# A change to a kernel

A Trainium2 kernel in raw Bass. Each change is traced through the code before it is run; then its result is given, and at the end why.

## The inputs

The reference program's inputs, by name, type and shape:

~~~text
x: float32 [6250, 64]
src: int32 [206250]
dst: int32 [206250]
edge_type_65: int32 [206250]
L0_gnn_W1: float32 [65, 64, 64]
L0_gnn_Wl1: float32 [64, 64]
L0_gnn_W2: float32 [65, 64, 64]
L0_gnn_Wl2: float32 [64, 64]
L1_gnn_W: float32 [8, 64, 64]
L1_gnn_a: float32 [8, 128, 1]
L1_gnn_merge_kernel: float32 [512, 64]
~~~

## The kernel

This version passes the check below. Parts that the changes do not touch are left out, as marked.

~~~python
import struct
from contextlib import ExitStack
import concourse.bass as bass
from concourse import mybir
ALU = mybir.AluOpType
ACT = mybir.ActivationFunctionType
AX = mybir.AxisListType
F32 = mybir.dt.float32
BF16 = mybir.dt.bfloat16
I32 = mybir.dt.int32
P = 128
N, E, D, R, H = 6250, 206250, 64, 65, 8
NB = -(-N // P)
U = 16
# ... lines 15 to 17 left out
NH = 13
CB = NH * P
FULL = E // P
REST = E - FULL * P
GROUPS = (range(0, 8), range(8, NH))
SPLIT = 19
LOW = 19 * P
END_NODE = 6354
TOP = 1 << 18
assert CB * P >= E + NB * P and FULL + 1 + NB <= CB
TC = 352
TH = 6
TB = 4
FW = D + H
RW = FW + 1
PARTS = 3
HP = PARTS * H
WIN = 16
NW = -(-N // WIN)
NZ = 392
# ... lines 38 to 49 stand in the diff
        body(0)
        with eng.Fori(1, n) as i:
            body(i)
    return run
def pipelined(eng, n, per, lag, first=1):
    def run(body):
        for i in range(first):
            body(i, range(per))
        with eng.Fori(first, n) as i:
            body(i, range(per))
        body(n, range(lag))
    return run
def there(i, u, per, n):
    return not isinstance(i, int) or 0 <= i * per + u < n
# ... lines 64 to 72 left out
def wait(eng, s, n):
    if not (isinstance(n, int) and n <= 0):
        eng.wait_ge(s, n)
C_ID, C_TRI, C_ONE, C_IOTA, C_IOB, C_W = 0, 128, 256, 384, 512, 512 + 50
C_SIGN = C_W + 1
C_LANE = C_SIGN + 1
C_FILL = C_LANE + 1
# ... lines 80 to 87 stand in the diff
END_CODE = struct.unpack("f", struct.pack("I", code_of(END_NODE, R)))[0]
def gnn_program(nc, x, src, dst, typ, W1, Wl1, W2, Wl2, W, a, merge, consts, out):
    with ExitStack() as ctx:
        def sb(name, shape, dt):
            return ctx.enter_context(nc.sbuf_tensor(name, shape, dt))
        def sem(name):
            return ctx.enter_context(nc.semaphore(name))
        table = nc.dram_tensor("message_table", [NB * P * R, D], F32, kind=DBG).ap()
        edge_rows = nc.dram_tensor("tile_edge_rows", [6, CB], F32, kind=DBG).ap()
        first_nodes = nc.dram_tensor("first_nodes", [1, CB], F32, kind=DBG).ap()
        node_rows = nc.dram_tensor("node_rows", [NB * P, RW], F32, kind=DBG).ap()
        source_parts = nc.dram_tensor("source_parts", [NB * P, HP], BF16, kind=DBG).ap()
        cst = sb("cst", [P, C_T], F32)
        xh = sb("xh", [P, 2 * NB * D], F32)
        x2w = sb("x2w", [P, NB * RW], F32)
        rowplan = sb("rowplan", [P, NI + 256], I32)
        wbuf = sb("wbuf", [P, (R + 1) * D], F32)
# ... lines 105 to 107 left out
        smalli = sb("smalli", [P, 4, NB + 1], I32)
        tick = sb("tick", [1, 4], F32)
        stat = sb("stat", [P, 4, 2 * NG], F32)
        idxr = sb("idxr", [P, U], I32)
        ring = sb("ring", [P, RB * RW], F32)
# ... lines 113 to 115 left out
        identb = sb("identb", [P, P], BF16)
        onesb = sb("onesb", [P, P], BF16)
        AW = NZ * ZW
        arena = sb("arena", [P, AW], F32)
        xs = xh[:, 0:NB * D].rearrange("p (b f) -> p b f", f=D)
        hs = xh[:, NB * D:2 * NB * D].rearrange("p (b f) -> p b f", f=D)
        x2 = x2w.rearrange("p (b f) -> p b f", f=RW)
# ... lines 123 to 127 left out
        binrow = rowplan[0:1, 0:CB]
        at_bin, at_tile, at_slot = (rowplan[32 * k:32 * k + 1, 0:NI] for k in (1, 2, 3))
        at_landed = rowplan[64:65, NI:NI + NK]
        at_need = rowplan[32:33, NI:NI + NT // GB]
        payr = ring[:, 0:U * RW].rearrange("p (u f) -> p u f", f=RW)
        step_no = ring[:, U * RW:U * RW + NI]
# ... lines 134 to 140 stand in the diff
        sco = wbuf[:, a0 + 256:a0 + 512].rearrange("p (k u h) -> p k u h", k=4, h=H)
        att = wbuf[:, a0 + 512:a0 + 768].rearrange("p (k u h) -> p k u h", k=4, h=H)
# ... lines 143 to 149 stand in the diff
        zn = [ring[:, 512 + 1024 * k:1536 + 1024 * k] for k in range(2)]
        znT = [ohw[:, 1024 * k:1024 + 1024 * k] for k in range(2)]
        res = xh[:, 0:NG * 2 * D].rearrange("p (g f) -> p g f", f=D)
        ps = ctx.enter_context(nc.psum_tensor("ps", [P, 8 * 512], F32))
        ident = cst[:, C_ID:C_ID + P]
        tri = cst[:, C_TRI:C_TRI + P]
        ones = cst[:, C_ONE:C_ONE + P]
        iota = cst[:, C_IOTA:C_IOTA + P]
        iotab = cst[:, C_IOB:C_IOB + NB + 1]
        wones = cst[:, C_W:C_W + 1]
        edge_lo, edge_no, edge_off = (cst[:, C_EDGE + 4 * k:C_EDGE + 4 * k + 4] for k in range(3))
        def bank(n, w=512, parts=P):
            return ps[0:parts, 512 * n:512 * n + w]
        off = [0]
        def carve(words):
            a0 = off[0]
            off[0] += words
            assert off[0] <= AW, off[0]
            return arena[:, a0:a0 + words]
        stage = [carve(TH * TC) for _ in range(2)]
        idx1 = carve(CB).bitcast(I32)
        lo_f = carve(CB)
        norm = carve(CB)
        work_a, work_b = (carve(CB) for _ in range(2))
        rows_x, rows_y, cols_x, cols_y, type_words, element = (carve(CB) for _ in range(6))
        bin_of = carve(CB // 2).bitcast(BF16)
        dst_i, src_i, typ_i = (t.bitcast(I32) for t in (cols_x, cols_y, type_words))
        in_bin = rows_y[:, 0:CB // 2].bitcast(BF16)
        tile_no, tile_mask = norm, lo_f
        by_rows, by_cols = (rows_x, rows_y), (cols_x, cols_y)
        ends, edges, back = x2w[:, 1024:1024 + 4 * NH], x2w[0:NH, 0:4 * P], x2w[0:NH, 4 * P:6 * P]
        first_key, last_key = element[0:1, :], ohw[0:1, 0:CB]
        head_max, later_max = ring[0:1, U * RW:U * RW + CB + 1], cols_x[0:1, :]
        is_head = rows_y[0:1, :]
# ... lines 184 to 190 stand in the diff
        edges_loaded = sem("edges_loaded")
        tile_numbers_loaded = sem("tile_numbers_loaded")
        rows_sorted = sem("rows_sorted")
# ... lines 194 to 222 left out
        first_nodes_ready = sem("first_nodes_ready")
        first_nodes_stored = sem("first_nodes_stored")
        first_nodes_spread = sem("first_nodes_spread")
        step_masks_ready = sem("step_masks_ready")
# ... lines 227 to 232 stand in the diff
        sums_zeroed = [sem(f"sums_zeroed{k}") for k in range(3)]
        layer1_out = sem("layer1_out")
        x1_ready = sem("x1_ready")
# ... lines 236 to 251 left out
        parts_loaded = sem("parts_loaded")
# ... lines 253 to 255 left out
        windows_made = sem("windows_made")
        windows_turned = sem("windows_turned")
        windows_back = sem("windows_back")
        sources_picked = sem("sources_picked")
        scores_ready = sem("scores_ready")
        att_ready = sem("att_ready")
        weights_made = sem("weights_made")
        batch_summed = sem("batch_summed")
        sums_added = sem("sums_added")
        sum_steps = sem("sum_steps")
        score_steps = sem("score_steps")
# ... lines 267 to 278 left out
        NJ = CB // U
# ... lines 280 to 286 left out
        def emptied(k, l):
            return k // TB + 2 * TH // TB * NB * l
        def store_table(sp, l):
            tv = table.rearrange("(b p r) f -> b p (r f)", p=P, r=R)
            @passes(sp, NB)
            def _(b):
                for h in range(2):
                    w = TH * TC - (D if h else 0)
                    k = h * TH + TH - 1
                    wait(sp, bank_emptied[k % TB], b * (2 * TH // TB) + (emptied(k, l) + 1))
                    sp.dma_start(tv[bass.ds(b, 1), :, h * TH * TC:h * TH * TC + w].rearrange("b p c -> (b p) c"),
# ... lines 298 to 301 left out
        def take_rows(act, l, rows, b):
            wait(act, rows_turned, b + l * NB)
            nc.scalar.copy(xr.rearrange("p (q f) -> p q f", q=2), rows[:, bass.ds(b, 1), :].to_broadcast([P, 2, D])).then_inc(rows_in, 1)
        def take_turned(act, l, b, buf):
            wait(act, rows_turned, b + (l * NB + 1))
            nc.scalar.copy(xrT[:, buf, :], bank(4, P)).then_inc(rows_turned_back, 1)
        def empty_half(act, l, rows, b, buf, h, ahead):
# ... lines 309 to 311 left out
            for c in range(TH):
                k = h * TH + c
                wait(act, table_product, b * 2 * TH + (k + 1 + l * 2 * TH * NB))
# ... lines 315 to 329 left out
        def multiply_half(pe, l, b, buf, h, ahead):
            if h == 0:
                wait(pe, rows_turned_back, b + (l * NB + 1))
            for c in range(TH):
                k = h * TH + c
                wait(pe, bank_emptied[k % TB], b * (2 * TH // TB) + emptied(k, l))
                q = slice(c % 2 * D, c % 2 * D + D)
                pe.matmul(bank(k % TB, TC), xrT[q, buf, :], wbuf[q, k * TC:k * TC + TC], start=True, stop=True).then_inc(table_product, 1)
# ... lines 338 to 349 left out
        def sources(m):
# ... lines 351 to 357 left out
            slots, parity = {
# ... lines 359 to 382 left out
        def take_blocks(act, m, l=0):
            for j, chunk in enumerate(chunks(m % 2)):
# ... lines 385 to 387 left out
                nc.scalar.copy(landing(m, l)[:, chunk[0] * P:chunk[0] * P + w], bank(5 + n % 3, w)).then_inc(blocks_back, 1)
        def tile_values(eng, row, i, h, most):
            return row_values(eng, row, i * U + h * HALF, HALF, most)
        def row_values(eng, row, first, n, most):
            return nc.values_load_multi_w_load_instructions(
                row[0:1, bass.ds(first, n)], engines=[eng.engine], min_val=0, max_val=most,
                skip_runtime_bounds_check_because="the chip counts at most NB - 1 bins before any tile")[1]
        def load_indices(act, l):
            @passes(act, NJ)
            def _(i):
                for h in range(2):
                    wait(act, used[h], i + l * NJ)
                    nc.scalar.copy(idxr[:, h * HALF:(h + 1) * HALF], idx1[:, bass.ds(i * U + h * HALF, HALF)]).then_inc(ready[h], 1)
        def gather_rows(pool, l):
            @passes(pool, NJ)
            def _(i):
                for h in range(2):
# ... lines 405 to 407 left out
                    for k in range(h * HALF, (h + 1) * HALF):
                        nc.gpsimd.indirect_dma_start(
                            payr[:, k, 0:D], None, table, bass.IndirectOffsetOnAxis(ap=idxr[:, k:k + 1], axis=0),
                        ).then_inc(slot[k], 16)
        def sum_messages(pe, l):
            @passes(pe, NJ)
            def _(i):
                for h in range(2):
                    wait(pe, weighed[h], i + (l * NJ + 1))
                    at = tile_values(pe, binrow, i, h, NB - 1)
                    for k in range(h * HALF, (h + 1) * HALF):
                        wait(pe, slot[k], i * 16 + 16 * (GATHERED[l] + 1))
                        ins = pe.matmul(ps[:, bass.ds(at[k - h * HALF] * D, D)], ohr[:, k, :], payr[:, k, 0:D],
                                        start=False, stop=False, skip_group_check=True)
                    ins.then_inc(used[h], 1)
        def weighted_onehots(dve, l):
            @passes(dve, NJ)
            def _(i):
                for h in range(2):
                    wait(dve, used[h], i + l * NJ)
                    for k in range(h * HALF, (h + 1) * HALF):
                        ins = nc.vector.tensor_scalar(ohr[:, k, :], iota, lo_f[:, bass.ds(i * U + k, 1)],
                                                      norm[:, bass.ds(i * U + k, 1)], ALU.is_equal, ALU.mult)
                    ins.then_inc(weighed[h], 1)
        def bin_sizes(pe):
# ... lines 433 to 438 left out
            wd = CB // 4
            pe.wait_ge(tile_masks, 1)
            for j in range(4):
                if j:
# ... lines 443 to 448 stand in the diff
                skip_runtime_bounds_check_because="the plan on the chip holds no other numbers")[1]
        def picked(k):
            return bank(2 + k % 2, GB * HP)
# ... lines 452 to 455 left out
        def _(sp):
# ... lines 457 to 459 left out
            sp.dma_start(cst[:, :], consts[:, 0:C_T]).then_inc(constants_loaded, 16)
            sp.dma_start(tile_no, consts[:, C_T:C_T + CB]).then_inc(tile_numbers_loaded, 16)
# ... lines 462 to 465 left out
            w4 = [wbuf[q * D:q * D + D, :].rearrange("d (r h) -> d r h", h=D) for q in range(2)]
            for q in range(2):
                sp.dma_start(w4[q][:, 0:R, :], W1.rearrange("r d h -> d r h")).then_inc(weights1_loaded, 16)
                sp.dma_start(w4[q][:, R, :], Wl1).then_inc(weights1_loaded, 16)
# ... lines 470 to 478 left out
            for q in range(2):
                sp.dma_start(w4[q][:, 0:R, :], W2.rearrange("r d h -> d r h")).then_inc(weights2_loaded, 16)
                sp.dma_start(w4[q][:, R, :], Wl2).then_inc(weights2_loaded, 16)
# ... lines 482 to 485 left out
            sp.dma_start(step_no, consts[:, C_T:C_T + NI]).then_inc(steps_loaded, 16)
            store_table(sp, 1)
            sp.wait_ge(alpha_copied, NB)
# ... lines 489 to 495 stand in the diff
            rows = node_rows[0:(NG - 1) * 2 * P, :].rearrange("(g q r n) f -> q n g r f", q=8, r=2, n=WIN)
            rest = node_rows[(NG - 1) * 2 * P:NB * P, :].rearrange("(q r n) f -> q n r f", r=2, n=WIN)
            xv = x2w[:, 0:NG * 2 * D].rearrange("p (g r f) -> p g r f", r=2, f=D)
            for q in range(8):
                for r in range(2):
                    sp.dma_start(xv[q * WIN:q * WIN + WIN, 0:NG - 1, r, :], rows[q, :, :, r, 0:D]).then_inc(residual_loaded, 16)
            for q in range(4):
                sp.dma_start(xv[q * WIN:q * WIN + WIN, NG - 1, :, :], rest[q, :, :, 0:D]).then_inc(residual_loaded, 16)
            @passes(sp, NT // U)
# ... lines 505 to 509 left out
            full = out[0:(NG - 1) * 2 * P, :].rearrange("(g q r n) f -> q r n g f", q=8, r=2, n=WIN)
            for q in range(8):
                for r in range(2):
                    sp.dma_start(full[q, r], rv[q * WIN:q * WIN + WIN, 0:NG - 1, r, :]).then_inc(result_stored, 16)
            left = N - (NG - 1) * 2 * P
            for q in range(4):
                for r in range(2):
                    n0 = (NG - 1) * 2 * P + (q * 2 + r) * WIN
                    n1 = min(n0 + WIN, N)
                    if n1 > n0:
                        sp.dma_start(out[n0:n1, :], rv[q * WIN:q * WIN + n1 - n0, NG - 1, r, :]).then_inc(result_stored, 16)
            sp.wait_ge(result_stored, 16 * (16 + -(-left // WIN)))
        @block.scalar
        def _(act):
            act.wait_ge(pads_written, 1)
# ... lines 525 to 531 stand in the diff
            empty(act, 0, xs, 0, BEFORE)
            for m in range(WEIGHTS):
                take_blocks(act, m)
                empty(act, 0, xs, BEFORE + m, BEFORE + m + 1)
            act.wait_ge(tile_edges_turned, 1)
            nc.scalar.copy(edges, bank(6, 4 * P, NH)).then_inc(tile_edges_copied, 1)
# ... lines 538 to 542 left out
            for a, row in enumerate((first_key, last_key, head_max[:, 0:CB], later_max)):
# ... lines 544 to 547 left out
            act.dma_start(edge_rows[5:6, :], head_max[:, 1:CB + 1]).then_inc(run_ends_stored, 16)
# ... lines 549 to 558 left out
            take_turned(act, 1, 0, 0)
            empty(act, 1, hs, 0, BEFORE2)
            for m in range(WEIGHTS):
# ... lines 562 to 575 stand in the diff
            nc.scalar.activation(stat[:, 2, 0:NB], stat[:, 1, 0:NB], ACT.Sqrt).then_inc(deviation_ready[0], 1)
            act.wait_ge(x1_ready, 1)
            @pipelined(act, NB, 1, 1, first=2)
            def _(b, us):
                wait(act, alpha_rows_turned, b)
                if there(b, 0, 1, NB):
                    nc.scalar.copy(xr[:, 0:D], x2[:, bass.ds(b, 1), 0:D].rearrange("p b f -> p (b f)")).then_inc(alpha_rows_in, 1)
# ... lines 583 to 600 stand in the diff
                wait(act, merged_product, g - 1)
                act.wait_ge(means_turned, g + 1)
                for q in range(0, n, 4):
                    ins = nc.scalar.copy(znT[g % 2].rearrange("p (h q n) -> p q n h", h=H, q=8)[:, q:q + 4, :, :],
# ... lines 605 to 609 left out
        def _(pe):
# ... lines 611 to 622 left out
            for a in range(4):
                ins = pe.transpose(bank(6)[0:NH, a * P:a * P + P], ends[:, a * NH:a * NH + NH], ident)
# ... lines 625 to 627 left out
            for a in range(2):
                ins = pe.transpose(bank(7)[:, a * 16:a * 16 + NH], back[:, a * P:a * P + P], ident[0:NH, 0:NH])
# ... lines 630 to 649 left out
            for m in range(WEIGHTS):
                turn_blocks(pe, m, 1)
                multiply(pe, 1, BEFORE2 + m, BEFORE2 + m + 1)
# ... lines 653 to 666 stand in the diff
            pe.wait_ge(sums_zeroed[1], 1)
            sum_messages(pe, 1)
            pe.wait_ge(merge_copied, 1)
            @pipelined(pe, NB, 1, 1, first=2)
            def _(b, us):
                wait(pe, alpha_rows_back, b)
                if there(b, 0, 1, NB):
                    wait(pe, alpha_rows_in, b + 1)
                    pe.transpose(bank(6, P), xr[:, :], ident).then_inc(alpha_rows_turned, 1)
                if there(b, -1, 1, NB):
# ... lines 677 to 705 stand in the diff
                        ins.then_inc(sources_picked, 1)
            for g in range(NG + 1):
                if g < NG:
# ... lines 709 to 713 left out
                if g:
                    a = g - 1
                    n = NJG[a] * WIN
# ... lines 717 to 722 left out
        def _(dve):
            links = [0]
            def link(ins):
                links[0] += 1
                ins.then_inc(v, 1)
                dve.wait_ge(v, links[0])
            V = nc.vector
            V.memset(dst_i[:, FULL:CB], END_NODE)
            V.memset(src_i[:, FULL:CB], 0)
            V.memset(xr[:, :], 0.0)
            V.memset(tick[:, :], 0.0)
            V.memset(typ_i[:, FULL:CB], R).then_inc(pads_written, 1)
# ... lines 735 to 739 left out
            link(V.tensor_scalar(rows_x.bitcast(I32), dst_i, 7, None, ALU.arith_shift_right))
            link(V.tensor_copy(bin_of, rows_x.bitcast(I32)))
            dve.wait_ge(constants_loaded, 16)
            link(V.tensor_tensor(small[:, 11, :], tri[:, 0:NB + 1], ident[:, 0:NB + 1], ALU.add))
            def count_bin(b, before):
                wait(dve, v, b + before)
                V.tensor_scalar(in_bin, bin_of, iotab[:, bass.ds(b, 1)], 0.0, ALU.is_equal, ALU.add,
                                accum_out=small[:, 0, bass.ds(b, 1)]).then_inc(v, 1)
            def place_tiles():
# ... lines 749 to 752 left out
                link(V.tensor_scalar(smalli[0:NB + 1, 3, 0:1], smalli[0:NB + 1, 2, 0:1], 7, None, ALU.arith_shift_right))
# ... lines 754 to 756 left out
                wd = CB // 4
                V.tensor_scalar(tile_mask[0:NB, :], tile_no[0:NB, :], small[0:NB, 7, 0:1], None, ALU.is_ge).then_inc(tile_masks, 1)
                for j in range(4):
                    dve.wait_ge(tile_row, j + 1)
                    V.tensor_copy(binrow[:, j * wd:j * wd + wd], bank(7)[0:1, 0:wd]).then_inc(tile_row_copied, 1)
            before = links[0]
# ... lines 763 to 765 left out
            links[0] += NB + 1
            dve.wait_ge(v, links[0])
            V.memset(stat[:, 1, 0:1], 0.0).then_inc(bins_counted, 1)
            code = code_rows = rows_y.bitcast(I32)
            def node_bits(node):
                link(V.tensor_scalar(rows_x, node, LOW - 0.5, None, ALU.subtract))
                link(V.scalar_tensor_tensor(rows_y, rows_x, -1.0, rows_x, ALU.mult, ALU.max))
# ... lines 773 to 775 left out
            dve.wait_ge(edges_loaded, 80)
# ... lines 777 to 788 left out
            def both(lo, hi):
# ... lines 790 to 792 left out
                dve.wait_ge(v, links[0])
# ... lines 794 to 817 left out
            def slots(s, n, step, moved):
# ... lines 819 to 888 left out
            def signal():
                dve.wait_ge(v, links[0]).then_inc(rows_sorted, 1)
# ... lines 891 to 919 left out
            r3 = lambda t: t.rearrange("p (h c) -> p h c", c=P)
            words, kinds, highs = cols_x.bitcast(I32), type_words.bitcast(I32), cols_y.bitcast(I32)
            code = rows_y.bitcast(I32)
            link(V.tensor_scalar(words, code, (1 << SPLIT) - 1, None, ALU.bitwise_and))
            V.tensor_scalar(highs, code, SPLIT, None, ALU.arith_shift_right).then_inc(v, 1)
            V.tensor_scalar(kinds, words, 1.0 / N, 0.5 / N - 0.5, ALU.mult, ALU.add).then_inc(v, 1)
            links[0] += 2
            dve.wait_ge(v, links[0])
# ... lines 928 to 934 left out
            dve.wait_ge(v, links[0])
# ... lines 936 to 940 left out
            code = lo_f.bitcast(I32)
            word, kind = work_a.bitcast(I32), work_b.bitcast(I32)
            link(V.tensor_scalar(word, code, (1 << SPLIT) - 1, None, ALU.bitwise_and))
            link(V.tensor_scalar(kind, word, 1.0 / N, 0.5 / N - 0.5, ALU.mult, ALU.add))
            link(V.scalar_tensor_tensor(word, kind, -float(N), word, ALU.mult, ALU.add))
            link(V.scalar_tensor_tensor(idx1, word, float(R), kind, ALU.mult, ALU.add))
            link(V.tensor_scalar(word, code, 31, None, ALU.arith_shift_right))
            link(V.scalar_tensor_tensor(kind, code, SPLIT, word, ALU.arith_shift_right, ALU.bitwise_xor))
            link(V.tensor_scalar(word, kind, P - 1, None, ALU.bitwise_and))
# ... lines 950 to 952 left out
            V.memset(head_max[:, CB:CB + 1], float(TOP - P * CB)).then_inc(v, 1)
            V.tensor_tensor(is_head[:, 1:CB], first_key[:, 1:CB], last_key[:, 0:CB - 1], ALU.not_equal).then_inc(v, 1)
            links[0] += 3
            dve.wait_ge(v, links[0])
            link(V.scalar_tensor_tensor(first_key, is_head, float(P), tile_no[0:1, :], ALU.mult, ALU.mult))
            link(V.tensor_tensor(head_max[:, 0:CB], head_max[:, 0:CB], first_key, ALU.max))
            V.tensor_tensor_scan(last_key, head_max[:, 0:CB], head_max[:, 0:CB], 0.0, ALU.max, ALU.max).then_inc(v, 1)
            V.scalar_tensor_tensor(is_head, is_head, float(TOP), first_key, ALU.mult, ALU.subtract).then_inc(v, 1)
            links[0] += 2
            dve.wait_ge(v, links[0])
            V.tensor_tensor(first_key[:, 1:CB], first_key[:, 1:CB], last_key[:, 0:CB - 1], ALU.max).then_inc(v, 1)
            V.tensor_tensor(later_max, later_max, is_head, ALU.max).then_inc(v, 1)
            links[0] += 2
            dve.wait_ge(v, links[0])
            V.tensor_tensor_scan(head_max[:, 0:CB][:, ::-1], later_max[:, ::-1], later_max[:, ::-1], float(TOP - P * CB),
                                 ALU.max, ALU.max).then_inc(run_ends_ready, 1)
            dve.wait_ge(run_ends_turned, 1)
            V.tensor_copy(head_at[:, :, 0], bank(7)[:, 0:NH]).then_inc(v, 1)
            V.tensor_copy(next_at[:, :, P - 1], bank(7)[:, 16:16 + NH]).then_inc(v, 1)
            links[0] += 2
            dve.wait_ge(v, links[0])
            V.tensor_tensor_scan(cols_x, cols_y, cols_y, 0.0, ALU.max, ALU.max).then_inc(v, 1)
            V.tensor_tensor_scan(rows_y[:, ::-1], rows_x[:, ::-1], rows_x[:, ::-1], 0.0, ALU.max, ALU.max).then_inc(v, 1)
            links[0] += 2
            dve.wait_ge(v, links[0])
            link(V.tensor_tensor(cols_y, cols_x, rows_y, ALU.add))
            link(V.tensor_scalar(cols_y, cols_y, -1.0, float(TOP), ALU.mult, ALU.add))
            link(V.reciprocal(cols_x, cols_y))
            link(V.scalar_tensor_tensor(rows_x, kinds, float(R), cols_x, ALU.is_lt, ALU.mult))
# ... lines 982 to 995 left out
            V.memset(dst_i[:, FULL:CB], END_NODE)
            V.memset(src_i[:, FULL:CB], 0).then_inc(pads2_written, 1)
# ... lines 998 to 1005 left out
            layer_sums(0).then_inc(layer1_out, 1)
            dve.wait_ge(edges2_loaded, 64)
            node_bits(dst_i)
# ... lines 1009 to 1023 stand in the diff
                link(V.tensor_scalar(rows_y, near, edge_lo[:, g:g + 1], 0.0, ALU.is_lt, ALU.add, accum_out=firsts[:, g:g + 1]))
            link(V.tensor_scalar(last_tile, firsts, -1.0, 0.0, ALU.add, ALU.max))
            link(V.tensor_tensor(steps, last_tile, edge_no, ALU.add))
            link(V.tensor_tensor(needs, last_tile, edge_off, ALU.add))
            dve.wait_ge(steps_loaded, 16)
            for g in range(4):
                ins = V.tensor_scalar(step_masks[g], step_no, steps[:, g:g + 1], None, ALU.is_ge)
            ins.then_inc(step_masks_ready, 1)
# ... lines 1032 to 1044 stand in the diff
            link(V.tensor_scalar(at_need, at_need, 3, None, ALU.arith_shift_right))
            V.tensor_scalar(at_need, at_need, 1.0, None, ALU.add)
            link(V.tensor_scalar(rowplan[64:P, 0:NI], rowplan[64:P, 0:NI], 1.0, None, ALU.add))
            V.tensor_scalar(at_landed, at_tile[:, GB - 1:NI:GB], 1.0, None, ALU.add)
            link(V.tensor_scalar(rowplan[96:P, 0:NI], rowplan[96:P, 0:NI], RB - 1, None, ALU.bitwise_and))
            link(V.tensor_scalar(rowplan[96:P, 0:NI], rowplan[96:P, 0:NI], float(RW), None, ALU.mult))
# ... lines 1051 to 1053 left out
            def normed(k, y, o, scratch, n):
                link(V.tensor_reduce(stat[:, 0, 0:n], y, AX.X, ALU.add))
                link(V.tensor_scalar(stat[:, 0, 0:n], stat[:, 0, 0:n], 1.0 / D, None, ALU.mult))
                link(V.tensor_tensor(y, y, stat[:, 0, 0:n, None].to_broadcast([P, n, D]), ALU.subtract))
                link(V.tensor_tensor(scratch, y, y, ALU.mult))
                link(V.tensor_reduce(stat[:, 1, 0:n], scratch, AX.X, ALU.add))
                V.tensor_scalar(stat[:, 1, 0:n], stat[:, 1, 0:n], 1.0 / D, EPS, ALU.mult, ALU.add).then_inc(variance_ready[k], 1)
                dve.wait_ge(deviation_ready[k], 1)
                link(V.reciprocal(stat[:, 3, 0:n], stat[:, 2, 0:n]))
                return V.tensor_tensor(o, y, stat[:, 3, 0:n, None].to_broadcast([P, n, D]), ALU.mult)
# ... lines 1064 to 1067 left out
            def _(b):
                wait(dve, alpha_product, b + 1)
                V.tensor_copy(asrc[:, bass.ds(b, 1), :].rearrange("p b f -> p (b f)"), bank(7, H))
                V.tensor_copy(x2[:, bass.ds(b, 1), D + 1:RW].rearrange("p b f -> p (b f)"), bank(7)[:, H:2 * H]).then_inc(alpha_copied, 1)
# ... lines 1072 to 1074 left out
            link(V.tensor_tensor(left, asrc, asrcb[:, :, 0:H], ALU.subtract))
            link(V.tensor_copy(asrcb[:, :, H:2 * H], left))
            V.tensor_tensor(asrcb[:, :, 2 * H:HP], left, asrcb[:, :, H:2 * H], ALU.subtract).then_inc(parts_ready, 1)
            V.tensor_copy(identb[:, :], ident)
# ... lines 1079 to 1081 left out
            links[0] += 1
            dve.wait_ge(v, links[0])
            for h in range(H):
# ... lines 1085 to 1138 stand in the diff
            link(V.reciprocal(inv, inv))
            V.memset(res[64:P, 2 * (NG - 1):2 * NG, :], 0.0)
            for g in range(NG + 2):
                if g < NG:
                    n = 2 * NJG[g]
                    wait(dve, means_turned, g - 1)
                    V.tensor_tensor(zn[g % 2][:, 0:n * D].rearrange("p (b f) -> p b f", f=D), zacc[:, g * WIN:g * WIN + n, 0:D],
                                    inv[:, g * WIN:g * WIN + n, None].to_broadcast([P, n, D]), ALU.mult).then_inc(means_ready, 1)
                if g >= 2:
                    a = g - 2
                    n = NJG[a] * WIN
# ... lines 1150 to 1153 left out
            link(V.scalar_tensor_tensor(res, res, 0.2, res, ALU.mult, ALU.max))
# ... lines 1155 to 1158 left out
        def _(pool):
# ... lines 1160 to 1170 left out
            for n in range(NT // GB):
                wait(pool, tiles_in, (n + 1) * GB - U)
                if n >= RB // GB:
                    need = nc.values_load_multi_w_load_instructions(
                        at_need[0:1, n - RB // GB:n - RB // GB + 1], engines=[pool.engine], min_val=1, max_val=NK)[1]
                    pool.wait_ge(batch_summed, need[0])
                pool.wait_ge(pool_ticks, 4 * NJ + n)
                nc.gpsimd.tensor_tensor(tick[:, 0:1], tick[:, 1:2], tick[:, 2:3], ALU.add).then_inc(pool_ticks, 1)
                for t in range(n * GB, n * GB + GB):
                    nc.gpsimd.indirect_dma_start(
                        ring[:, t % RB * RW:t % RB * RW + RW], None, node_rows, bass.IndirectOffsetOnAxis(ap=dst_of[:, t:t + 1], axis=0),
                    ).then_inc(slot[t % U], 16)
DBG = "Internal"
_INS = ['x', 'src', 'dst', 'edge_type_65', 'L0_gnn_W1', 'L0_gnn_Wl1', 'L0_gnn_W2', 'L0_gnn_Wl2',
        'L1_gnn_W', 'L1_gnn_a', 'L1_gnn_merge_kernel']
def constants():
    import numpy as np
    c = np.zeros((P, C_END), np.float32)
    c[:, C_ID:C_ID + P] = np.eye(P)
    c[:, C_TRI:C_TRI + P] = np.triu(np.ones((P, P)), 1)
    c[:, C_ONE:C_ONE + P] = 1
    c[:, C_IOTA:C_IOTA + P] = np.arange(P)
    c[:, C_IOB:C_IOB + 50] = np.arange(50)
    c[:, C_W] = 1
    c[:, C_SIGN] = 1 - 2 * (np.arange(P) % 2)
    c[:, C_LANE] = np.arange(P)
    c[:, C_FILL:C_FILL + NB] = np.array([code_of(b * P, R) for b in range(NB)], np.uint32).view(np.float32)
    b = np.arange(4) * P + np.arange(P)[:, None]
    c[:, C_EDGE:C_EDGE + 4] = b * WIN
# ... lines 1200 to 1207 stand in the diff
    import concourse.bacc as _bacc
    from concourse import mybir as _mybir
    from concourse.bass_utils import run_bass_kernel_spmd as _run
# ... lines 1211 to 1220 left out
~~~

## The check

Each version is built for the chip and then run in the instruction-level simulator with its race detector on. The run must end, and the outputs must be finite and agree with the reference within bounds. A version can fail by a data race, a semaphore race, a deadlock, NaN or inf, wrong values, a read of memory that it has not written, or a refusal by the build. The simulator fills memory that was never written with NaN and refuses most reads of bytes that still belong to an earlier tile.

## Change 1, to the kernel above

~~~diff
--- before.py
+++ after.py
@@ -38,12 +38,13 @@
 ZW = D + 1
 GB = 8
 NK = 252
+GU = 12
 NI = GB * NK
 RB = 64
 NT = 1632
 NG = -(-NZ // WIN)
 EPS = 1e-5
-assert 2 * TH * TC == (R + 1) * D and NB % 2 and NK % 4 == 0 and NT % WIN == 0
+assert 2 * TH * TC == (R + 1) * D and NB % 2 and NK % GU == 0 and NT % WIN == 0
 assert NI >= -(-E // P) + NW - 1 and NT >= NI - NW + 1
 def passes(eng, n):
     def run(body):
@@ -80,8 +81,7 @@
 C_EDGE = C_FILL + NB + 1
 C_T = C_EDGE + 12
 C_I = C_T + NI
-C_B = C_I + CB
-C_END = C_B + NZ
+C_END = C_I + CB
 def code_of(node, kind):
     v = node - LOW
     return (((v + P if v >= 0 else 4096 + P - 1 - v) << SPLIT) | kind * N)
@@ -134,7 +134,7 @@
         asrc = ring[:, 3200:3200 + NB * H].rearrange("p (b h) -> p b h", h=H)
         asrcb = ring[:, 3600:3600 + NB * HP // 2].bitcast(BF16).rearrange("p (b h) -> p b h", h=HP)
         ohw = ohr.rearrange("p u e -> p (u e)")
-        src_of = wbuf[:, 0:CB]
+        src_rel = wbuf[:, 0:NI // 2].bitcast(BF16)
         dst_of = wbuf[:, CB:2 * CB].bitcast(I32)
         a0 = 2 * CB
         oh = wbuf[:, a0:a0 + 256].bitcast(BF16).rearrange("p (k u n) -> p k u n", k=4, n=WIN)
@@ -143,7 +143,6 @@
         woh = ohw.rearrange("p (k u n h) -> p k u n h", k=2, u=GB, h=H)
         ohT = rowplan[0:WIN, 0:GB * P].bitcast(BF16).rearrange("p (k u e) -> p k u e", k=2, e=P)
         srcb = xh[0:WIN, 0:NZ * HP // 2].bitcast(BF16)
-        bin16 = xh[:, 5728:5728 + NZ]
         wmb = xh[:, 4704:4704 + H * P].rearrange("p (h o) -> p h o", o=P)
         x1p = x2w[:, 0:NG * 2 * D].rearrange("p (g f) -> p g f", f=D)
         inv = ring[:, 0:NZ]
@@ -184,7 +183,13 @@
         near = rows_x
         step_masks = [t[:, 0:NI // 2].bitcast(BF16) for t in (rows_y, cols_x, cols_y, element)]
         need_masks = [bin_of[:, 208 * g:208 * g + NT // GB] for g in range(4)]
-        node_of, dst_word = work_a, work_b.bitcast(I32)
+        dst_word = work_b.bitcast(I32)
+        src_parts = [work_a.bitcast(BF16)[:, CB * k:CB * k + CB] for k in range(2)]
+        src_rel_made = carve(NI // 2).bitcast(BF16)
+        wd = NI // 4
+        step_tile = [type_words.bitcast(I32)[:, wd * k:wd * k + wd] for k in range(2)]
+        step_window = cols_y[:, NI // 2:NI // 2 + wd]
+        choice = [rows_x.bitcast(BF16)[:, wd * k:wd * k + wd] for k in range(4)]
         zacc = arena.rearrange("p (b z) -> p b z", z=ZW)
         constants_loaded = sem("constants_loaded")
         dst_loaded = sem("dst_loaded")
@@ -227,6 +232,10 @@
         need_masks_ready = sem("need_masks_ready")
         steps_summed = sem("steps_summed")
         steps_taken = sem("steps_taken")
+        source_parts_ready = sem("source_parts_ready")
+        choice_made = sem("choice_made")
+        choice_used = sem("choice_used")
+        sources_taken = sem("sources_taken")
         plan_ready = sem("plan_ready")
         edge_words_copied = sem("edge_words_copied")
         pool_ticks = sem("pool_ticks")
@@ -443,6 +452,8 @@
                     pe.wait_ge(tile_row_copied, j)
                 pe.matmul(bank(7)[0:1, 0:wd], wones[0:NB - 1, :], tile_mask[0:NB - 1, j * wd:j * wd + wd],
                           start=True, stop=True).then_inc(tile_row, 1)
+        def holding(c):
+            return range(max(c * wd - NW + 1, 0) // P, min((c * wd + wd - 1) // P, NH - 1) + 1)
         def batch_values(eng, row, k, most, least=0):
             return nc.values_load_multi_w_load_instructions(
                 row[0:1, bass.ds(k * GB, GB)], engines=[eng.engine], min_val=least, max_val=most,
@@ -489,7 +500,6 @@
             sp.dma_start(node_rows.rearrange("(b p) f -> p b f", p=P), x2).then_inc(node_rows_stored, 16)
             sp.wait_ge(parts_ready, 1)
             sp.dma_start(source_parts.rearrange("(b p) f -> p b f", p=P), asrcb).then_inc(parts_stored, 16)
-            sp.dma_start(bin16, consts[:, C_B:C_END]).then_inc(parts_loaded, 16)
             sp.wait_ge(parts_stored, 16)
             sp.dma_start(srcb.rearrange("n (b f) -> n b f", f=HP), source_parts.rearrange("(b n) f -> n b f", n=WIN)).then_inc(parts_loaded, 16)
             sp.wait_ge(residual_blank, 1)
@@ -525,7 +535,7 @@
             for t, d in ((src_i, src), (typ_i, typ)):
                 act.dma_start(t[:, 0:FULL], d[0:FULL * P].rearrange("(p c) -> p c", c=FULL)).then_inc(edges_loaded, 16)
                 act.dma_start(t[0:REST, FULL:FULL + 1], d[FULL * P:E].rearrange("(p c) -> p c", c=1)).then_inc(edges_loaded, 16)
-            act.dma_start(element, consts[:, C_I:C_B]).then_inc(edges_loaded, 16)
+            act.dma_start(element, consts[:, C_I:C_END]).then_inc(edges_loaded, 16)
             act.wait_ge(x_loaded, 32)
             take_rows(act, 0, xs, 0)
             take_turned(act, 0, 0, 0)
@@ -562,14 +572,15 @@
                 take_blocks(act, m, 1)
                 empty(act, 1, hs, BEFORE2 + m, BEFORE2 + m + 1)
             act.wait_ge(first_nodes_ready, 1)
-            act.dma_start(first_nodes, node_of[0:1, :]).then_inc(first_nodes_stored, 16)
+            act.dma_start(first_nodes.rearrange("a (h q) -> q (a h)", q=P), cols_x.rearrange("q (h c) -> q h c", c=P)[:, :, 0]).then_inc(first_nodes_stored, 16)
             empty(act, 1, hs, BEFORE2 + WEIGHTS, BEFORE2 + WEIGHTS + 2)
             act.wait_ge(first_nodes_stored, 16)
             act.dma_start(near, first_nodes.to_broadcast([P, CB])).then_inc(first_nodes_spread, 16)
             empty(act, 1, hs, BEFORE2 + WEIGHTS + 2, 2 * NB)
             for c in range(TB):
                 act.wait_ge(table_product, 4 * TH * NB)
-            nc.scalar.copy(src_of, node_of)
+            act.wait_ge(sources_taken, 4)
+            nc.scalar.copy(src_rel, src_rel_made)
             nc.scalar.copy(dst_of, dst_word).then_inc(edge_words_copied, 1)
             load_indices(act, 1)
             act.wait_ge(variance_ready[0], 1)
@@ -583,18 +594,18 @@
                 if there(b, -1, 1, NB):
                     wait(act, alpha_product, b - 1)
                     nc.scalar.copy(xrT[0:D, 0, :], bank(6, P, D)).then_inc(alpha_rows_back, 1)
-            @pipelined(act, NK // 4, 4, 1)
+            @pipelined(act, NK // GU, GU, 1)
             def _(i, us):
                 for u in us:
-                    if there(i, u, 4, NK):
-                        wait(act, sources_picked, i * 4 + (u - 1))
-                        wait(act, windows_turned, i * 4 + (u + 1))
+                    if there(i, u, GU, NK):
+                        wait(act, sources_picked, i * GU + (u - 1))
+                        wait(act, windows_turned, i * GU + (u + 1))
                         nc.scalar.copy(ohT[:, u % 2, :, :].rearrange("n u e -> n (u e)"),
                                        bank(u % 2, 512, WIN).bitcast(BF16)).then_inc(windows_back, 1)
-                    if there(i, u - 1, 4, NK):
+                    if there(i, u - 1, GU, NK):
                         g = (u - 1) % 4
-                        wait(act, weights_made, i * 4 + (u - 4))
-                        wait(act, scores_ready, i * 4 + u)
+                        wait(act, weights_made, i * GU + (u - 4))
+                        wait(act, scores_ready, i * GU + u)
                         nc.scalar.activation(att[:, g, :, :], sco[:, g, :, :], ACT.Exp).then_inc(att_ready, 1)
             for g in range(NG):
                 n = NJG[g]
@@ -653,14 +664,24 @@
             multiply(pe, 1, BEFORE2 + WEIGHTS, 2 * NB)
             pe.wait_ge(blocks_back, chunks_by(WEIGHTS + 2) + chunks_by(WEIGHTS))
             pe.wait_ge(step_masks_ready, 1)
-            wd = NI // 4
+            pe.wait_ge(source_parts_ready, 2)
+            made = 0
             for c in range(4):
-                wait(pe, steps_taken, c - 2)
+                wait(pe, sources_taken, c)
+                wait(pe, steps_taken, c)
                 for g in range(4):
                     ins = pe.matmul(bank(5 + c % 3, wd), onesb[:, :], step_masks[g][:, c * wd:c * wd + wd], start=(g == 0), stop=(g == 3))
                 ins.then_inc(steps_summed, 1)
+                for h in holding(c):
+                    pe.wait_ge(choice_made, made + 1)
+                    made += 1
+                    for k in range(2):
+                        ins = pe.matmul(bank(5 + (c + 1) % 3, wd), src_parts[k][:, h * P:h * P + P], choice[(made - 1) % 4],
+                                        start=(h == holding(c)[0] and k == 0), stop=(h == holding(c)[-1] and k == 1))
+                    ins.then_inc(choice_used, 1)
             pe.wait_ge(need_masks_ready, 1)
-            pe.wait_ge(steps_taken, 2)
+            pe.wait_ge(steps_taken, 4)
+            pe.wait_ge(sources_taken, 4)
             for g in range(4):
                 ins = pe.matmul(bank(6, NT // GB), onesb[:, :], need_masks[g], start=(g == 0), stop=(g == 3))
             ins.then_inc(steps_summed, 1)
@@ -677,29 +698,29 @@
                     wait(pe, alpha_copied, b - 1)
                     pe.matmul(bank(7, 2 * H), xrT[0:D, 0, :], wa[:, :], start=True, stop=True).then_inc(alpha_product, 1)
             pe.wait_ge(alpha_copied, NB)
-            pe.wait_ge(parts_loaded, 32)
-            @pipelined(pe, NK // 4, 4, 2)
+            pe.wait_ge(parts_loaded, 16)
+            @pipelined(pe, NK // GU, GU, 2)
             def _(i, us):
                 for u in us:
-                    if there(i, u, 4, NK):
-                        wait(pe, windows_back, i * 4 + (u - 1))
-                        wait(pe, windows_made, i * 4 + (u + 1))
+                    if there(i, u, GU, NK):
+                        wait(pe, windows_back, i * GU + (u - 1))
+                        wait(pe, windows_made, i * GU + (u + 1))
                         for j in range(GB):
-                            ins = pe.transpose(bank(u % 2, 512, WIN).bitcast(BF16)[:, j * P:j * P + P], oh[:, u, j, :], identb[:, :])
+                            ins = pe.transpose(bank(u % 2, 512, WIN).bitcast(BF16)[:, j * P:j * P + P], oh[:, u % 4, j, :], identb[:, :])
                         ins.then_inc(windows_turned, 1)
-                    if there(i, u - 2, 4, NK):
-                        k = i * 4 + (u - 2)
+                    if there(i, u - 2, GU, NK):
+                        k = i * GU + (u - 2)
                         slots = batch_values(pe, at_slot, k, (RB - 1) * RW)
-                        wait(pe, sums_added, i * 4 + (u - 3))
-                        wait(pe, weights_made, i * 4 + (u - 1))
+                        wait(pe, sums_added, i * GU + (u - 3))
+                        wait(pe, weights_made, i * GU + (u - 1))
                         for j in range(GB):
                             ins = pe.matmul(summed(u, j), woh[:, u % 2, j, :, :].rearrange("p n h -> p (n h)"),
                                             ring[:, bass.ds(slots[j], ZW)], start=True, stop=True)
                         ins.then_inc(batch_summed, 1)
-                    if there(i, u, 4, NK):
-                        windows = batch_values(pe, at_bin, i * 4 + u, NW - 1)
-                        wait(pe, scores_ready, i * 4 + (u - 1))
-                        wait(pe, windows_back, i * 4 + (u + 1))
+                    if there(i, u, GU, NK):
+                        windows = batch_values(pe, at_bin, i * GU + u, NW - 1)
+                        wait(pe, scores_ready, i * GU + (u - 1))
+                        wait(pe, windows_back, i * GU + (u + 1))
                         for j in range(GB):
                             ins = pe.matmul(picked(u)[:, j * HP:j * HP + HP], ohT[:, u % 2, j, :],
                                             srcb[:, bass.ds(windows[j] * HP, HP)], start=True, stop=True)
@@ -1009,15 +1030,20 @@
             link(V.scalar_tensor_tensor(code_rows, code_rows, SPLIT, src_i, ALU.logical_shift_left, ALU.bitwise_or))
             link(V.tensor_scalar(rows_x, rows_y, cst[:, C_SIGN:C_SIGN + 1], None, ALU.mult))
             sort_words()
+            link(V.tensor_scalar(rows_x.bitcast(I32), code_rows, SPLIT, None, ALU.arith_shift_right))
+            link(V.tensor_scalar(cols_y.bitcast(I32), rows_x.bitcast(I32), 4095, None, ALU.bitwise_and))
+            link(V.tensor_scalar(rows_x, rows_y, 0.0, -2.0, ALU.is_lt, ALU.mult))
+            link(V.tensor_scalar(cols_y, cols_y.bitcast(I32), 0.5 - P, None, ALU.add))
+            link(V.scalar_tensor_tensor(cols_x, rows_x, 1.0, cols_y, ALU.add, ALU.mult))
+            link(V.tensor_scalar(cols_x, cols_x, LOW - 0.5, None, ALU.add))
+            V.tensor_copy(rows_x.bitcast(I32), cols_x).then_inc(first_nodes_ready, 1)
+            dve.wait_ge(first_nodes_ready, 1)
+            link(V.tensor_scalar(cols_y.bitcast(I32), rows_x.bitcast(I32), P - 1, None, ALU.bitwise_and))
+            link(V.tensor_copy(src_parts[0], cols_y.bitcast(I32)))
+            V.tensor_tensor(src_parts[1], cols_x, src_parts[0], ALU.subtract).then_inc(source_parts_ready, 1)
             blocks_in(WEIGHTS - 1)
-            code = type_words.bitcast(I32)
-            link(V.tensor_scalar(dst_word, code, (1 << SPLIT) - 1, None, ALU.bitwise_and))
-            link(V.tensor_scalar(rows_x.bitcast(I32), code, SPLIT, None, ALU.arith_shift_right))
-            link(V.tensor_scalar(rows_x.bitcast(I32), rows_x.bitcast(I32), 4095, None, ALU.bitwise_and))
-            link(V.tensor_scalar(rows_y, type_words, 0.0, -2.0, ALU.is_lt, ALU.mult))
-            link(V.tensor_scalar(cols_x, rows_x.bitcast(I32), 0.5 - P, None, ALU.add))
-            link(V.scalar_tensor_tensor(cols_y, rows_y, 1.0, cols_x, ALU.add, ALU.mult))
-            V.tensor_scalar(node_of, cols_y, LOW - 0.5, None, ALU.add).then_inc(first_nodes_ready, 1)
+            V.tensor_scalar(dst_word, type_words.bitcast(I32), (1 << SPLIT) - 1, None, ALU.bitwise_and).then_inc(source_parts_ready, 1)
+            dve.wait_ge(source_parts_ready, 2)
             dve.wait_ge(first_nodes_spread, 16)
             firsts, last_tile, steps, needs = (small[:, k, 0:4] for k in (4, 5, 6, 7))
             for g in range(4):
@@ -1032,13 +1058,25 @@
             for g in range(4):
                 ins = V.tensor_scalar(need_masks[g], step_no[:, GB - 1:NT:GB], needs[:, g:g + 1], None, ALU.is_ge)
             ins.then_inc(need_masks_ready, 1)
-            wd = NI // 4
+            made = 0
             for c in range(4):
                 dve.wait_ge(steps_summed, c + 1)
                 cols = slice(c * wd, c * wd + wd)
+                link(V.scalar_tensor_tensor(step_tile[c % 2], bank(5 + c % 3, wd), -1.0, step_no[:, cols], ALU.mult, ALU.add))
                 V.tensor_scalar(at_bin[:, cols], bank(5 + c % 3)[32:33, 0:wd], -1.0, None, ALU.add)
                 V.scalar_tensor_tensor(rowplan[64:P, cols], bank(5 + c % 3)[64:P, 0:wd], -1.0, step_no[64:P, cols],
                                        ALU.mult, ALU.add).then_inc(steps_taken, 1)
+                V.tensor_scalar(step_window, bank(5 + c % 3, wd), float(WIN), -float(WIN), ALU.mult, ALU.add).then_inc(v, 1)
+                links[0] += 1
+                dve.wait_ge(v, links[0])
+                for h in holding(c):
+                    wait(dve, choice_used, made - 3)
+                    V.tensor_scalar(choice[made % 4], step_tile[c % 2], cst[:, C_LANE:C_LANE + 1], P * h - 1.0,
+                                    ALU.subtract, ALU.is_equal).then_inc(choice_made, 1)
+                    made += 1
+                dve.wait_ge(choice_used, made)
+                V.tensor_tensor(src_rel_made[:, cols], bank(5 + (c + 1) % 3, wd), step_window, ALU.subtract).then_inc(sources_taken, 1)
+                dve.wait_ge(sources_taken, c + 1)
             dve.wait_ge(steps_summed, 5)
             dve.wait_ge(steps_taken, 4)
             link(V.scalar_tensor_tensor(at_need, bank(6)[32:33, 0:NT // GB], GB - 2.0, step_no[32:33, 0:NT:GB], ALU.add, ALU.add))
@@ -1085,54 +1123,51 @@
                 for r in range(2):
                     link(V.tensor_copy(wmb[r * D:r * D + D, h, r * D:r * D + D], wm[h % 2 * D:h % 2 * D + D, h // 2, :]))
             dve.wait_ge(edge_words_copied, 1)
-            dve.wait_ge(parts_loaded, 32)
+            dve.wait_ge(parts_loaded, 16)
             dve.wait_ge(sums_cleared, 1)
             before = links[0]
-            @pipelined(dve, NK // 4, 4, 3)
+            @pipelined(dve, NK // GU, GU, 3)
             def _(i, us):
                 for u in us:
-                    k = i * 4 + u
-                    if there(i, u, 4, NK):
-                        tiles = batch_values(dve, at_tile, k, CB - 1)
-                        windows = batch_values(dve, at_bin, k, NW - 1)
-                        wait(dve, windows_turned, i * 4 + (u - 3))
-                        for j in range(GB):
-                            ins = V.tensor_scalar(oh[:, u, j, :], iota[:, 0:WIN], bin16[:, bass.ds(windows[j], 1)],
-                                                  src_of[:, bass.ds(tiles[j], 1)], ALU.add, ALU.is_equal)
-                        ins.then_inc(windows_made, 1)
-                    if there(i, u - 2, 4, NK):
+                    k = i * GU + u
+                    if there(i, u, GU, NK):
+                        wait(dve, windows_turned, i * GU + (u - 3))
+                        V.tensor_tensor(oh[:, u % 4, :, :], iota[:, None, 0:WIN].to_broadcast([P, GB, WIN]),
+                                        src_rel[:, bass.ds(k * GB, GB)][:, :, None].to_broadcast([P, GB, WIN]),
+                                        ALU.is_equal).then_inc(windows_made, 1)
+                    if there(i, u - 2, GU, NK):
                         g = (u - 2) % 4
-                        wait(dve, batch_summed, i * 4 + (u - 3))
-                        wait(dve, att_ready, i * 4 + (u - 1))
+                        wait(dve, batch_summed, i * GU + (u - 3))
+                        wait(dve, att_ready, i * GU + (u - 1))
                         V.tensor_tensor(woh[:, g % 2, :, :, :], oh[:, g, :, :, None].to_broadcast([P, GB, WIN, H]),
                                         att[:, g, :, None, :].to_broadcast([P, GB, WIN, H]), ALU.mult).then_inc(weights_made, 1)
-                    if there(i, u - 1, 4, NK):
+                    if there(i, u - 1, GU, NK):
                         g = (u - 1) % 4
-                        slots = batch_values(dve, at_slot, i * 4 + (u - 1), (RB - 1) * RW)
+                        slots = batch_values(dve, at_slot, i * GU + (u - 1), (RB - 1) * RW)
                         last = nc.values_load_multi_w_load_instructions(
-                            at_landed[0:1, bass.ds(i * 4 + (u - 1), 1)], engines=[dve.engine], min_val=1, max_val=CB)[1]
-                        wait(dve, sources_picked, i * 4 + u)
-                        wait(dve, att_ready, i * 4 + (u - 4))
+                            at_landed[0:1, bass.ds(i * GU + (u - 1), 1)], engines=[dve.engine], min_val=1, max_val=CB)[1]
+                        wait(dve, sources_picked, i * GU + u)
+                        wait(dve, att_ready, i * GU + (u - 4))
                         V.tensor_reduce(sco[:, g, :, :], picked(g).rearrange("p (k c h) -> p k h c", c=PARTS, h=H),
                                         AX.X, ALU.add).then_inc(score_steps, 1)
-                        wait(dve, score_steps, i * 12 + (3 * u - 2))
+                        wait(dve, score_steps, i * 3 * GU + (3 * u - 2))
                         dve.wait_ge(tiles_in, last[0])
                         for j in range(GB):
                             ins = V.tensor_tensor(sco[:, g, j, :], sco[:, g, j, :], ring[:, bass.ds(slots[j] + ZW, H)], ALU.add)
                         ins.then_inc(score_steps, 1)
-                        wait(dve, score_steps, i * 12 + (3 * u - 1))
+                        wait(dve, score_steps, i * 3 * GU + (3 * u - 1))
                         V.scalar_tensor_tensor(sco[:, g, :, :], sco[:, g, :, :], 0.2, sco[:, g, :, :], ALU.mult, ALU.max).then_inc(score_steps, 1)
-                        wait(dve, score_steps, i * 12 + 3 * u)
+                        wait(dve, score_steps, i * 3 * GU + 3 * u)
                         V.tensor_scalar(sco[:, g, :, :], sco[:, g, :, :], 2.0, -2.0, ALU.min, ALU.max).then_inc(scores_ready, 1)
-                    if there(i, u - 3, 4, NK):
-                        windows = batch_values(dve, at_bin, i * 4 + (u - 3), NW - 1)
-                        wait(dve, batch_summed, i * 4 + (u - 2))
+                    if there(i, u - 3, GU, NK):
+                        windows = batch_values(dve, at_bin, i * GU + (u - 3), NW - 1)
+                        wait(dve, batch_summed, i * GU + (u - 2))
                         for j in range(GB):
                             z = zacc[:, bass.ds(windows[j], 1), :].rearrange("p b z -> p (b z)")
-                            wait(dve, sum_steps, i * 4 * GB + ((u - 3) * GB + j))
+                            wait(dve, sum_steps, i * GU * GB + ((u - 3) * GB + j))
                             ins = V.tensor_tensor(z, z, summed((u - 3) % 4, j), ALU.add)
                             ins.then_inc(sum_steps, 1)
-                        dve.wait_ge(sum_steps, i * 4 * GB + (u - 2) * GB).then_inc(sums_added, 1)
+                        dve.wait_ge(sum_steps, i * GU * GB + (u - 2) * GB).then_inc(sums_added, 1)
             dve.wait_ge(sums_added, NK)
             dve.wait_ge(tiles_in, NT)
             link(V.tensor_scalar(inv[:, :, None], zacc[:, :, D:ZW], 1e-30, None, ALU.max))
@@ -1200,8 +1235,7 @@
     c[:, C_EDGE + 4:C_EDGE + 8] = np.where(b < NW, b, 1e6)
     c[:, C_EDGE + 8:C_EDGE + 12] = np.where(b < NW, 0, 1e6)
     c[:, C_T:C_T + NI] = np.arange(NI)
-    c[:, C_B:C_END] = np.arange(NZ) * WIN
-    c[:, C_I:C_B] = (np.arange(NH)[None, :, None] * (P * P) + np.arange(P)[:, None, None] * P + np.arange(P)).reshape(P, CB)
+    c[:, C_I:C_END] = (np.arange(NH)[None, :, None] * (P * P) + np.arange(P)[:, None, None] * P + np.arange(P)).reshape(P, CB)
     return c
 def kernel(**inputs):
     import numpy as _np
~~~

### Trace

1. Hunks in order.
- GU = 12 replaces the batch unroll of 4. The assert becomes NK % GU.
- C_B and its constants go. C_END = C_I + CB.
- `src_of` becomes bf16 `src_rel` in wbuf, and `bin16` goes.
- New views: `src_parts` (work_a), `src_rel_made` (new carve), `step_tile` (type_words), `step_window` (cols_y), `choice` (rows_x).
- Four new semaphores.
- `holding(c)` is added. One parts load goes, so parts_loaded drops from 32 to 16.
- ACT stores first nodes from cols_x column 0. It waits for sources_taken 4 and copies `src_rel`.
- PE adds choice matmuls on banks 5 to 7.
- DVE derives node numbers from rows_y before `blocks_in`, and makes the choices and `src_rel_made`.
- The batch loops use GU, and one tensor_tensor makes eight one-hots.

2. Sizes. NI = 2016, wd = 504, 252 / 12 = 21, and CB = 1664. One PSUM operand is 504 fp32 words, inside a bank. Printed carves are 4224 + 11·1664 + 832 + 1008 = 24368 words, against AW = 392·65 = 25480. `place_tiles` and the bin-size code assign their own `wd`, so `holding` keeps 504. `src_rel` takes 1008 words of wbuf, below dst_of at 1664.

3. Values of the parts. The constants give row layout element = h·P·P + p·P + c, so partition p of block h is tile 128h + p. That is the contraction axis of `src_parts[k][:, h * P:h * P + P]`. Code to node: for v ≥ 0, (v + P) + 0.5 − P + LOW − 0.5 = v + LOW. For v < 0 the field is P − 1 − v; adding 0.5 − P and negating gives v + 0.5, then v + LOW. The low part is under 128 and the high part is a multiple of 128, at most 49·128. Both are exact in bf16. The printed layer 1 code also takes its sorted words from rows_y.

4. Choice. `step_tile` is step_no − sum, one less than the tile. `(step_tile - lane) == P * h - 1` gives tile = 128h + lane. `holding`: c=0 gives 0..3; c=1 gives 0..7 (1007 // 128 = 7); c=2 gives 4..11; c=3 gives 8..12. That is 25 in all. The tile range of c=1 is 504 − 390 = 114 up to 1007, which is covered.
Subtracting 16·(sum − 1) leaves src − window start. Values far from 0..15 may round in bf16 but not into that range.

5. Ring of four choices. DVE writes number m after choice_used ≥ m − 3, so number 4 waits for the first use. PE waits for choice_made 1, 2, ... 25 and reads (made − 1) % 4. Number 24 waits for 21 uses, so slot 0's user number 20 is done. Can the two stop each other? PE's first choice wait follows steps_summed 1, and DVE supplies the choices after it. No cycle.

6. Banks. The sum and choice banks are 5,6 / 6,7 / 7,5 / 5,6 for c = 0..3. Does PE overwrite a sum still being read for step_window? The next write into bank 5 is the c=2 choice, after sources_taken 2, while the bank-5 read precedes sources_taken 1. The c=3 sum in bank 5 waits for sources_taken 3. The mask sum in bank 6 waits for sources_taken 4. The two engines work in different banks, as the Trainium skill's PSUM page asks. Each DVE operation has one PSUM tensor input.

7. Scratch. step_tile fills type_words 0..1007; dst_word's read of type_words completes before `dve.wait_ge(source_parts_ready, 2)` passes. step_window is cols_y 1008..1511, past the mask's 1008 words. `choice` lies over `near`, whose four linked reads are over.

8. First nodes. The DMA view gives first_nodes[128h + q] = cols_x[q, 128h], tile by tile. The cols_x writer is linked before the ready signal, and its overwrite as a mask comes after first_nodes_spread. The one-word runs make 1664 short descriptors; no printed line shows the builder objecting.

9. What does first_nodes_ready protect? DVE: `V.tensor_copy(rows_x.bitcast(I32), cols_x).then_inc(first_nodes_ready, 1)`, then its own wait, then `link(V.tensor_scalar(cols_y.bitcast(I32), rows_x.bitcast(I32), P - 1, ...))`. That last instruction reads all of rows_x after the signal.
ACT: after `act.wait_ge(first_nodes_ready, 1)` it stores first_nodes, runs two blocks of `empty`, waits for first_nodes_stored 16 and issues `act.dma_start(near, first_nodes.to_broadcast([P, CB]))`. `near = rows_x`, so this writes the same bytes.

10. Is there another edge from that DVE read to the DMA? The read increments only v, and the printed ACT lines never wait on v. source_parts_ready follows the read, but only PE and DVE wait for it, and PE does so after `multiply(pe, 1, BEFORE2 + WEIGHTS, 2 * NB)`. The printed waits inside the empties are rows_turned and table_product, both from PE, and PE's multiplies wait on rows_turned_back and bank_emptied. first_nodes_stored covers the DMA's reading of cols_x and its write of first_nodes, not DVE's read of rows_x. In the old order the last operation carrying first_nodes_ready came after every rows_x read, and DVE next touched rows_x after the spread.
So a DVE read and a DMA write of rows_x are unordered in the printed code. Part of the empty body is left out, and an edge there would have to pass through DVE. In time the DVE read probably finishes well before the store's roughly 2 µs completion, but elapsed time is not a semaphore edge.

11. Waits of ACT. sources_taken 4 needs PE and DVE, which need blocks_back and first_nodes_spread, both issued by ACT earlier. No deadlock. `src_rel_made` is read before edge_words_copied is raised; where the arena is cleared is left out.

12. Batch loop. At k=0, 5 and 251, the slots of oh are 0, 1 and 3. Writing slot k % 4 waits for windows_turned k − 3, which covers turn k − 4. DVE's use of that slot, at stage k − 2, was issued earlier on DVE; overwriting it is a write after a read on one queue. PE's `summed(u, j)` serves batch u − 2 and DVE's serves (u − 3) % 4. The definition is left out, but the passing code already pairs argument 2 with 0, which fits parity, and 12 is a multiple of 4. score_steps advances 36 and sum_steps 96 per trip, matching `3 * GU` and `GU * GB`. Every stage has a tail: lags 1, 2 and 3 cover the last batches.

13. Operands of the one-hot: iota fp32 broadcast and src_rel bf16 broadcast into oh bf16, all SBUF from partition 0. `edge_words_copied` comes after the src_rel copy on ACT's in-order queue. parts_loaded now has one DMA, so 16 is its full count.

14. Weighing. The arithmetic, the banks and the loop counts close. What stays open is the rows_x read that moved behind first_nodes_ready while ACT's broadcast into `near` is released by that signal alone. A detector working from semaphore order would report it before any output is compared. The remaining doubt is an ordering in the unprinted part of the empties, or a detector that looks only at overlap in time. The forecast is a data race on rows_x.

Verdict before the run: it fails with a data race (chance of passing: 35 in 100).

### Result

The version was refused by the build.

~~~text
ValueError: Your last dimension for first_nodes ap.ap=[[1, 128], [128, 13]] isn't contiguous! This results in O(n) DMAs for 1 element each. Fix or silence with `dma_start(..., allow_slow_non_contiguous=True)` or `with nc.allow_non_contiguous_dma(reason=...)`, which add [1, 1] padding
  line 1252, in kernel: gnn_program(nc, *args, out)
  line 532, in gnn_program: @block.scalar
  line 575, in _: act.dma_start(first_nodes.rearrange("a (h q) -> q (a h)", q=P), cols_x.rearrange("q (h c) -> q h c", c=P)[:, :, 0]).then_inc(first_nodes_stored, 16)
~~~

## Trying a fix

The builder refuses the store into `first_nodes`: its view `"a (h q) -> q (a h)"` has ap [[1, 128], [128, 13]], so the last dimension steps 128 words and each of 13 · 128 elements is its own transfer. The changed `act.dma_start(first_nodes...)` line set this off. Its source, `[:, :, 0]` of `cols_x`, is stepped by 128 as well. Without the allowance that the message names, a repair needs unit-step runs on both sides. The only printed reader of `near` counts elements below `edge_lo`, so the order of the 1664 numbers is free. DVE can pack the 13 columns into `cols_y`, idle until `first_nodes_spread`, and the store can go partition by partition. Steps 9 and 10 found another slip: `first_nodes_ready` rises before DVE's last read of `rows_x`. The packing copy can carry it after that read.

~~~diff
--- before.py
+++ after.py
@@ -573,5 +573,5 @@
                 empty(act, 1, hs, BEFORE2 + m, BEFORE2 + m + 1)
             act.wait_ge(first_nodes_ready, 1)
-            act.dma_start(first_nodes.rearrange("a (h q) -> q (a h)", q=P), cols_x.rearrange("q (h c) -> q h c", c=P)[:, :, 0]).then_inc(first_nodes_stored, 16)
+            act.dma_start(first_nodes.rearrange("a (q h) -> q (a h)", q=P), cols_y[:, 0:NH]).then_inc(first_nodes_stored, 16)
             empty(act, 1, hs, BEFORE2 + WEIGHTS, BEFORE2 + WEIGHTS + 2)
             act.wait_ge(first_nodes_stored, 16)
@@ -1037,8 +1037,8 @@
             link(V.scalar_tensor_tensor(cols_x, rows_x, 1.0, cols_y, ALU.add, ALU.mult))
             link(V.tensor_scalar(cols_x, cols_x, LOW - 0.5, None, ALU.add))
-            V.tensor_copy(rows_x.bitcast(I32), cols_x).then_inc(first_nodes_ready, 1)
-            dve.wait_ge(first_nodes_ready, 1)
+            link(V.tensor_copy(rows_x.bitcast(I32), cols_x))
             link(V.tensor_scalar(cols_y.bitcast(I32), rows_x.bitcast(I32), P - 1, None, ALU.bitwise_and))
             link(V.tensor_copy(src_parts[0], cols_y.bitcast(I32)))
+            V.tensor_copy(cols_y[:, 0:NH], cols_x[:, 0:CB:P]).then_inc(first_nodes_ready, 1)
             V.tensor_tensor(src_parts[1], cols_x, src_parts[0], ALU.subtract).then_inc(source_parts_ready, 1)
             blocks_in(WEIGHTS - 1)
~~~

Both sides of the store now end in a run of 13 words, and 128 · 13 fills all 1664 words. The linked read of `rows_x` precedes the signal that releases the broadcast. `cols_y` is next written after `first_nodes_spread`, hence after the store. The counts do not depend on the order. The remaining risk is what the refusal hid: scratch overwritten before `blocks_in(WEIGHTS - 1)`, whose body is left out, and the new batch loop. A pass is somewhat more likely than not. Chance of passing: 66 in 100.

The patched version passed the check.

The pass confirms that the packed store builds and that the order of the numbers may change. It does not show that the `rows_x` race would have been reported, since the two mends ran together; the patched version was not run on a chip. The patch cures the fault. The store now also waits for the low parts. Calling `cols_y` idle until `first_nodes_spread` guessed at left-out `blocks_in`.

## Why change 1 failed

The deciding rule is the builder's: in raw Bass, a DMA access pattern whose last dimension is not contiguous is refused unless it is explicitly allowed. The DMA page of the Trainium skill gives the cost behind it, one descriptor per element, and advises rearranging. Before the change `act.dma_start(first_nodes, node_of[0:1, :])` moved one contiguous row on both sides, so the rule was met without any care for layout.

On a chip. The build refuses this version, so no program exists and nothing reaches a chip.

The trace in hindsight. Step 8 went wrong. It counted 1664 one-word runs and closed with "no printed line shows the builder objecting", so an absent rule was taken as permission. Writing out the DRAM pattern would have shown last step 128, where the replaced store had a contiguous row, and the DMA page warns against exactly this form.

Steps 9 and 10 put a race on `rows_x` first. The printed code does put a read of `rows_x` after `first_nodes_ready`; whether the detector reports it was not run, because the build stopped earlier. The patched version does not have it, since the packing copy raises the signal after that linked read. Step 14 compared the race only with output checks and did not rank the build before both.

For DVE's own read of the `oh` slot, step 12 leaned on the DVE queue alone. The printed code also has a semaphore chain for it: one stage before it rewrites the slot of batch k − 4, DVE waits for `batch_summed` k − 3, and PE raises that only after `weights_made` k − 3, which DVE's read of that slot raises. The sums of steps 2, 4 and 5 recount correctly.

To carry over. When a change to a raw Bass kernel gives a DMA a rearranged DRAM view, write out its [step, count] pairs and check that the last step is 1, because in raw Bass this builder refuses a strided last dimension that is not explicitly allowed. Settle that before ranking any race.
